# A change to a kernel

A Trainium2 kernel in Tile for eight cores. Each change is traced through the code before it is run; then its result is given, and at the end why.

## The inputs

From the reference program:

~~~python
kernel_name = 'mk_adj_preln_d1_adj_r2_c4dc38'
_drawn_inputs = setup_float32
def setup_float32(seed: int=0):
    np.random.seed(seed)
    _w = jnp.asarray
    def _rec_inputs():
        import jax
        import jax.numpy as jnp
        _gk = jax.random.key(0)
        x = 7.22e-05 + 1 * jax.random.normal(jax.random.fold_in(_gk, 1), (64, 128, 128), jnp.float32)
        _w = (1.0 + jnp.arange(128, dtype=jnp.float32)) ** (-0.5)
        _w = _w / _w.mean()
        _pij = jnp.clip(0.0625 * _w[:, None] * _w[None, :], 0.0, 1.0)
        _a = jax.random.uniform(jax.random.fold_in(_gk, 2), (64, 128, 128)) < _pij
        _af = _a.astype(jnp.float32)
        adj = _af
        _nm = jnp.ones((64, 128), dtype=bool)
        nodemask = jnp.where(_nm, 1.0, 0.0).astype(jnp.float32)
        return (x, adj, nodemask)
    x, adj, nodemask = _rec_inputs()
    def _L0_gnn_setup():
        import jax, jax.numpy as jnp
        import numpy as np
        B, N, D, C, L = (64, 256, 128, 128, 5)
        EDGE_P = 0.02
        def _gru_cell(m, h, w_ih, w_hh, b_ih, b_hh):
            gi = m @ w_ih.T + b_ih
            gh = h @ w_hh.T + b_hh
            i_r, i_z, i_n = jnp.split(gi, 3, axis=-1)
            h_r, h_z, h_n = jnp.split(gh, 3, axis=-1)
            r = jax.nn.sigmoid(i_r + h_r)
            z = jax.nn.sigmoid(i_z + h_z)
            n = jnp.tanh(i_n + r * h_n)
            return (1.0 - z) * n + z * h
        key = jax.random.key(0)
        ks = jax.random.split(key, 8)
        x = jax.random.normal(ks[0], (B, N, D), dtype=jnp.float32)
        adj = (jax.random.uniform(ks[1], (B, N, N)) < EDGE_P).astype(jnp.float32)
        mask = jnp.ones((B, N), dtype=jnp.float32)
        s = 1.0 / np.sqrt(C).astype(np.float32)
        weight = jax.random.uniform(ks[2], (L, C, C), minval=-s, maxval=s, dtype=jnp.float32)
        w_ih = jax.random.uniform(ks[3], (3 * C, C), minval=-s, maxval=s, dtype=jnp.float32)
        w_hh = jax.random.uniform(ks[4], (3 * C, C), minval=-s, maxval=s, dtype=jnp.float32)
        b_ih = jax.random.uniform(ks[5], (3 * C,), minval=-s, maxval=s, dtype=jnp.float32)
        b_hh = jax.random.uniform(ks[6], (3 * C,), minval=-s, maxval=s, dtype=jnp.float32)
        return dict(x=x, adj=adj, mask=mask, weight=weight, w_ih=w_ih, w_hh=w_hh, b_ih=b_ih, b_hh=b_hh)
    _L0_gnn_all = _L0_gnn_setup()
    _L0_gnn_in = {k: v for k, v in _L0_gnn_all.items() if k in ('weight', 'w_ih', 'w_hh', 'b_ih', 'b_hh')}
    del _L0_gnn_all
    return {'x': x, 'adj': adj, 'nodemask': nodemask, 'L0_gnn_weight': _L0_gnn_in['weight'], 'L0_gnn_w_ih': _L0_gnn_in['w_ih'], 'L0_gnn_w_hh': _L0_gnn_in['w_hh'], 'L0_gnn_b_ih': _L0_gnn_in['b_ih'], 'L0_gnn_b_hh': _L0_gnn_in['b_hh']}
def setup_float32(seed=0):
    import zlib
    import numpy as np
    out = dict(_drawn_inputs(seed))
    spreads = {}
    factors = {}
    for name, (base, spread) in spreads.items():
        noise = np.random.default_rng([zlib.crc32(name.encode()), seed]).standard_normal(out[name].shape)
        drawn = base * np.exp(spread * noise) if base else spread * noise
        out[name] = jnp.asarray(drawn.astype(out[name].dtype))
    for name, factor in factors.items():
        out[name] = (out[name] * factor).astype(out[name].dtype)
    return out
def setup_inputs():
    return {k: jnp.asarray(v).astype(jnp.bfloat16) for k, v in setup_float32(0).items()}
~~~

## The kernel

This version passes the check below.

~~~python
import concourse.tile as tile
from concourse import mybir, masks
from concourse.libnrt import ArmIdentity
from concourse.kernels.custom_comms.operand import get_peer_info
ACT = mybir.ActivationFunctionType
ALU = mybir.AluOpType
BF = mybir.dt.bfloat16
F32 = mybir.dt.float32
ENG = mybir.EngineType
SH = ("core_a", "core_b", "hbm")
def input_shard_spec():
    return {"x": (SH, None, None), "adj": (SH, None, None), "nodemask": (SH, None)}
def chip_pas(arm):
    base = arm.logical - arm.logical % 8
    by_logical = {ArmIdentity(k, n=128).logical: ArmIdentity(k, n=128).pa for k in range(128)}
    return [by_logical[base + r] for r in range(8)]
ORDER = """
bs0:D ve0:D bs2:D pow0:P dm:PE dm:PE dm:PE dm:PE dm:PE dm:PE dm:PE dm:PE dm:PE dm:PE whT:PE ap00:D ve2:P
ap01:D dm:PE dm:PE dm:PE dm:PE dm:PE dm:PE dm:PE tr0:PE whC:A pow2:P bs1:D ve1:P ev0:A wiT:PE a010:D pow1:P
ap20:D sm:PE dm:PE m00:PE ap21:D tr2:PE bs3:D ap11:D za00:PE ap10:D wiC:A a012:P mc00:A ra00:PE ag00:PE smc:A
ev2:A m02:PE tr1:PE hn00:PE ac00:A gz00:PE mc02:A a011:D ev1:D gr00:PE sz00:A ag02:PE ve3:P pow3:P sr00:A
m01:PE gi00:PE a013:P ap30:D mc01:A hn02:PE ac02:D ra02:PE ap31:D gr02:PE u00:P za02:PE sr02:A t00:D tr3:PE
gz02:PE ag01:PE na00:PE sz02:A n00:A gi02:PE ev3:D ra01:PE ac01:D t02:D m03:PE za01:PE gr01:PE v00:D mc03:A
gz01:PE hn01:PE sr01:A w00:P h00:D sz01:A ag03:PE na02:PE u02:P gi01:PE ac03:D ra03:PE m10:PE n02:A gr03:PE
za03:PE t01:D gz03:PE na01:PE w02:P mc10:A sr03:A ag10:PE hn03:PE sz03:A u01:P n01:A gi03:PE v02:D h02:D
za10:PE m12:PE ac10:D t03:D mc12:A gz10:PE v01:D w01:P ra10:PE gr10:PE ag12:PE na03:PE h01:D ac12:D hn10:PE
sz10:A gi10:PE m11:PE za12:PE sr10:A gz12:PE w03:P ra12:PE n03:A gr12:PE u03:P u10:P mc11:A t10:D sz12:A v03:D
hn12:PE ag11:PE h03:D ac11:D na10:PE gi12:PE w10:P sr12:A za11:PE t12:D w12:P m13:PE n10:A ra11:PE gz11:PE
hn11:PE u12:P v10:D gr11:PE mc13:A sz11:A sr11:A h10:D ag13:PE na12:PE gi11:PE ra13:PE ac13:D n12:A m20:PE
mc20:A za13:PE gr13:PE t11:D v12:D gz13:PE hn13:PE sr13:A w11:P ag20:PE na11:PE sz13:A gi13:PE n11:A h12:D
ac20:D u11:P ra20:PE m22:PE t13:D gr20:PE za20:PE mc22:A v11:D gz20:PE ag22:PE h11:D u13:P na13:PE w13:P
hn20:PE gi20:PE sr20:A sz20:A n13:A m21:PE ac22:D ra22:PE t20:D gr22:PE za22:PE mc21:A v13:D gz22:PE hn22:PE
ag21:PE sr22:A na20:PE h13:D ac21:D gi22:PE sz22:A m23:PE n20:A mc23:A u20:P t22:D v20:D za21:PE gz21:PE w20:P
ra21:PE w22:P gr21:PE ag23:PE sz21:A h20:D na22:PE sr21:A hn21:PE ac23:D n22:A gi21:PE u22:P m30:PE za23:PE
gz23:PE ra23:PE t21:D mc30:A gr23:PE v22:D ag30:PE h22:D sz23:A na21:PE hn23:PE gi23:PE w21:P sr23:A ac30:D
u21:P m32:PE ra30:PE gr30:PE t23:D n21:A za30:PE u23:P hn30:PE mc32:A sr30:A v21:D gz30:PE sz30:A gi30:PE
na23:PE ag32:PE ra32:PE n23:A h21:D m31:PE t30:D mc31:A w23:P u30:P za32:PE na30:PE ac32:D v23:D hn32:PE
gr32:PE n30:A h23:D ag31:PE gz32:PE gi32:PE hn31:PE ac31:D m33:PE sr32:A ra31:PE sz32:A gr31:PE w30:P za31:PE
v30:D t32:D h30:D mc33:A w32:P gz31:PE ag33:PE sr31:A sz31:A ac33:D na32:PE gi31:PE t31:D m40:PE n32:A mc40:A
za33:PE gz33:PE u32:P ra33:PE gr33:PE v32:D sz33:A hn33:PE ag40:PE h32:D sr33:A ac40:D na31:PE gi33:PE u31:P
m42:PE za40:PE t33:D n31:A gz40:PE ra40:PE gr40:PE hn40:PE v31:D mc42:A ag42:PE na33:PE w31:P sz40:A gi40:PE
h31:D sr40:A ac42:D za42:PE m41:PE ra42:PE t40:D n33:A gz42:PE gr42:PE mc41:A u33:P hn42:PE sz42:A w33:P
gi42:PE sr42:A ag41:PE na40:PE y40:P v33:D u40:D h33:D ac41:D ra41:PE m43:PE za41:PE gr41:PE w40:P t42:D
gz41:PE y42:P n40:A mc43:A hn41:PE v40:D sr41:A gi41:PE u42:P px0:PE na42:PE sz41:A n42:A w42:D h40:D ag43:PE
po0:PE ra43:PE za43:PE t41:D na41:PE px2:PE o0:A ac43:D y41:P hn43:PE snd0:P v42:D h42:D gr43:PE gz43:PE n41:A
gi43:PE w41:P sr43:A po2:PE u41:D o2:A v41:D t43:D h41:D sz43:A px1:PE na43:PE po1:PE n43:A y43:D snd2:P o1:A
w43:P u43:D v43:D h43:D px3a:PE px3b:PE po3b:PE snd1:P po3a:PE o3a:D o3b:A snd3:P
"""
def kernel(tc, ins, outs):
    nc = tc.nc
    with (
        tc.sbuf_pool(name="const", bufs=1) as cp,
        tc.sbuf_pool(name="work", bufs=4) as wp,
        tc.psum_pool(name="ps", bufs=2) as pp,
    ):
        ident = cp.tile([128, 128], BF, name="ident")
        masks.make_identity(nc, ident[:])
        ev = [cp.tile([128, 7, 256], BF, name=f"ev{g}") for g in range(4)]
        with tc.collective(replica_groups=[list(range(8))], shared_outs=[e[:] for e in ev], sems=4) as cc:
            body(tc, nc, cc, cp, wp, pp, ev, ident, ins, outs[0])
def body(tc, nc, cc, cp, wp, pp, ev, ident, ins, out):
    x, adj, mask = ins["x"], ins["adj"], ins["nodemask"]
    W, wih, whh = ins["L0_gnn_weight"], ins["L0_gnn_w_ih"], ins["L0_gnn_w_hh"]
    bih, bhh = ins["L0_gnn_b_ih"], ins["L0_gnn_b_hh"]
    B, L, NG, GB = 8, 5, 4, 2
    SPLIT = True
    C = GB * 128
    xr = cp.tile([128, NG, GB, 128], BF, name="xr")
    at = cp.tile([128, B, 128], BF, name="at")
    a01 = cp.tile([128, B, 128], BF, name="a01")
    wt = cp.tile([128, L, 128], BF, name="wt")
    wi = cp.tile([128, 3, 128], BF, name="wi")
    wh = cp.tile([128, 3, 128], BF, name="wh")
    wiT = cp.tile([128, 384], BF, name="wiT")
    whT = cp.tile([128, 384], BF, name="whT")
    sm = cp.tile([2, 384], BF, name="sm")
    ones = cp.tile([2, 1], BF, name="ones")
    smT = cp.tile([128, 4], F32, name="smT")
    warm = cp.tile([128, 1], F32, name="warm")
    wz = cp.tile([128, 512], BF, name="wz")
    mkb = cp.tile([128, B * 128], BF, name="mkb")
    stats = cp.tile([128, NG, GB, 6], F32, name="stats")
    mv = cp.tile([128, NG, GB, 2], F32, name="mv")
    rstd = cp.tile([128, NG, GB], F32, name="rstd")
    ve = cp.tile([128, NG, GB], F32, name="ve")
    nmr = cp.tile([128, NG, GB], F32, name="nmr")
    nhalf = cp.tile([128, B], F32, name="nhalf")
    h0 = cp.tile([128, NG, GB, 128], BF, name="h0")
    ot = [cp.tile([128, GB, 128], BF, name=f"ot{g}") for g in range(NG)]
    b_in, b_hn = smT[:, 2:3], smT[:, 3:4]
    xv = x.rearrange("(n b) j c -> n (b j) c", n=NG).rearrange("n (p s) c -> p n s c", s=GB)
    nc.vector.memset(wz[:], 0.0)
    nc.vector.memset(ones[:], 1.0)
    nc.sync.dma_start(out=xr[:, 0], in_=xv[:, 0])
    nc.scalar.dma_start(out=wh[:], in_=whh.rearrange("(p s) c -> p s c", s=3))
    nc.sync.dma_start(out=xr[:, 1:4], in_=xv[:, 1:4])
    nc.scalar.activation(warm[:], wz[:, 0:1], ACT.Sigmoid)
    nc.scalar.dma_start(out=wt[:, 0, :], in_=W[0])
    nc.sync.dma_start(out=sm[0:1, :], in_=bih.rearrange("(o p) -> o p", o=1))
    nc.scalar.dma_start(out=wi[:], in_=wih.rearrange("(p s) c -> p s c", s=3))
    nc.sync.dma_start(out=sm[1:2, :], in_=bhh.rearrange("(o p) -> o p", o=1))
    for b in range(0, B, GB):
        nc.sync.dma_start(out=at[:, b : b + GB, :], in_=adj[b : b + GB].rearrange("b i j -> i b j"))
    nc.sync.dma_start(out=wt[:, 1:3, :], in_=W[1:3].rearrange("l d e -> d l e"))
    nc.sync.dma_start(out=wt[:, 3:5, :], in_=W[3:5].rearrange("l d e -> d l e"))
    nc.sync.dma_start(out=mkb[:], in_=mask[:, :].flatten().partition_broadcast(128))
    V = {"D": nc.vector, "P": nc.gpsimd}
    E = {}
    def acopy(e, dst, src):
        if e == "A":
            nc.scalar.copy(dst, src)
        else:
            nc.vector.tensor_copy(dst, src)
    nc.gpsimd.memset(nhalf[:], -0.5)
    dmb = []
    def e_dm(e):
        if not dmb:
            dmb.append(pp.tile([128, C], F32, name="pw", tag="rz", bufs=2))
        nc.tensor.matmul(dmb[0][:], wz[:, 0:128], wz[:, 0:C], start=True, stop=True)
    E["dm"] = e_dm
    def ma(n, dt):
        return pp.tile([128, n], dt, name="ma", tag="ma", bufs=4)[:]
    def mm(out, lhs, rhs, start, stop):
        nc.tensor.matmul(out, lhs, rhs, start=start, stop=stop)
    def split(v, s):
        return v.rearrange("p (s c) -> p s c", s=s)
    def weights(nm, src, dst):
        box = {}
        def e_t(e):
            box["pt"] = split(ma(384, BF), 3)
            for s in range(3):
                nc.tensor.transpose(box["pt"][:, s, :], src[:, s, :], ident[:])
        def e_c(e):
            acopy(e, dst[:].rearrange("c (p s) -> c p s", s=3), box["pt"].rearrange("c s p -> c p s"))
        E[nm + "T"], E[nm + "C"] = e_t, e_c
    weights("wh", wh, whT)
    weights("wi", wi, wiT)
    bx0 = {}
    def e_sm(e):
        p = bx0["p"] = ma(4, F32)
        mm(p[:, 0:1], sm[:, 0:128], ones[:, 0:1], True, False)
        mm(p[:, 1:2], sm[:, 128:256], ones[:, 0:1], False, False)
        mm(p[:, 2:3], sm[0:1, 256:384], ones[0:1, 0:1], False, False)
        mm(p[:, 3:4], sm[:, 256:384], ident[0:2, 1:2], False, True)
    def e_smc(e):
        acopy(e, smT[:], bx0["p"])
    E["sm"], E["smc"] = e_sm, e_smc
    hs = {}
    def newh(g):
        hs[g] = wp.tile([128, C], BF, name=f"h{g}", tag=f"h{g}", bufs=3)
        return hs[g]
    def startup(g):
        def e_bs(e):
            for s in range(GB):
                nc.vector.bn_stats(stats[:, g, s, :], xr[:, g, s, :])
            for s in range(GB):
                nc.vector.bn_aggr(mv[:, g, s, :], stats[:, g, s, :])
        E[f"bs{g}"] = e_bs
        E[f"ve{g}"] = lambda e: V[e].tensor_scalar(ve[:, g, :], mv[:, g, :, 1], 1e-5, None, op0=ALU.add)
        def e_nm(e):
            if e == "D":
                nc.vector.scalar_tensor_tensor(nmr[:, g, :], mv[:, g, :, 0], -1.0, rstd[:, g, :], op0=ALU.mult, op1=ALU.mult)
            else:
                nc.gpsimd.tensor_scalar(nmr[:, g, :], mv[:, g, :, 0], -1.0, None, op0=ALU.mult)
                nc.gpsimd.tensor_mul(nmr[:, g, :], nmr[:, g, :], rstd[:, g, :])
        E[f"nm{g}"] = e_nm
        E[f"pow{g}"] = lambda e: nc.gpsimd.tensor_tensor(rstd[:, g, :], ve[:, g, :], nhalf[:, 0:GB], op=ALU.pow)
        def e_ap(e, s):
            if e == "A":
                nc.scalar.activation(h0[:, g, s, :], xr[:, g, s, :], ACT.Relu, bias=nmr[:, g, s : s + 1], scale=rstd[:, g, s : s + 1])
            else:
                nc.vector.tensor_scalar(h0[:, g, s, :], xr[:, g, s, :], mv[:, g, s, 0:1], rstd[:, g, s : s + 1],
                                        op0=ALU.subtract, op1=ALU.mult)
        for s in range(GB):
            E[f"ap{g}{s}"] = lambda e, s=s: e_ap(e, s)
        box = {}
        def e_tr(e):
            box["pt"] = split(ma(C, BF), GB)
            for s in range(GB):
                nc.tensor.transpose(box["pt"][:, s, :], h0[:, g, s, :], ident[:])
        def e_ev(e):
            src = box["pt"].rearrange("c s p -> c p s")
            dst = newh(g)[:].rearrange("c (p s) -> c p s", s=GB)
            if e == "A":
                nc.scalar.activation(dst, src, ACT.Relu)
            else:
                nc.vector.tensor_scalar(dst, src, 0.0, None, op0=ALU.max)
        E[f"tr{g}"], E[f"ev{g}"] = e_tr, e_ev
        gs = slice(g * GB, (g + 1) * GB)
        def e_a01(e):
            if e == "D":
                nc.vector.tensor_scalar(a01[:, gs, :], at[:, gs, :], 0.0, None, op0=ALU.not_equal)
            else:
                nc.gpsimd.tensor_scalar(a01[:, gs, :], at[:, gs, :], 0.0, 0.0, op0=ALU.is_equal, op1=ALU.is_equal)
        E[f"a01{g}"] = e_a01
    def layer(l, g):
        bx = {}
        k = f"{l}{g}"
        def T(nm):
            bx[nm] = wp.tile([128, C], BF, name=nm, bufs=6)
            return bx[nm][:]
        def e_m(e):
            bx["h"] = hs[g]
            bx["pm"] = ma(C, F32)
            for b in range(GB):
                nc.tensor.matmul(bx["pm"][:, b * 128 : (b + 1) * 128], bx["h"][:, b * 128 : (b + 1) * 128],
                                 wt[:, l, :], start=True, stop=True)
        def e_ag(e):
            bx["pa"] = ma(C, F32)
            for b in range(GB):
                nc.tensor.matmul(bx["pa"][:, b * 128 : (b + 1) * 128], bx["m"][:, b * 128 : (b + 1) * 128],
                                 a01[:, g * GB + b, :], start=True, stop=True)
        def e_ra(e):
            bx["pr"] = pp.tile([128, C], F32, name="pr", tag="rz", bufs=2)
            mm(bx["pr"][:], whT[:, 0:128], hs[g][:], True, False)
        def e_za(e):
            bx["pz"] = pp.tile([128, C], F32, name="pz", tag="rz", bufs=2)
            mm(bx["pz"][:], whT[:, 128:256], hs[g][:], True, False)
        def e_hn(e):
            bx["hi"] = pp.tile([128, 2, C], F32, name="phi", tag="hi", bufs=2)
            mm(bx["hi"][:, 0, :], whT[:, 256:384], hs[g][:], True, True)
        E["m" + k], E["ag" + k], E["ra" + k], E["za" + k], E["hn" + k] = e_m, e_ag, e_ra, e_za, e_hn
        E["mc" + k] = lambda e: acopy(e, T("m"), bx["pm"])
        E["ac" + k] = lambda e: acopy(e, T("a"), bx["pa"])
        E["gr" + k] = lambda e: mm(bx["pr"][:], wiT[:, 0:128], bx["a"][:], False, True)
        E["gz" + k] = lambda e: mm(bx["pz"][:], wiT[:, 128:256], bx["a"][:], False, True)
        E["gi" + k] = lambda e: mm(bx["hi"][:, 1, :], wiT[:, 256:384], bx["a"][:], True, False)
        E["sr" + k] = lambda e: nc.scalar.activation(T("r"), bx["pr"][:], ACT.Sigmoid, bias=smT[:, 0:1])
        E["sz" + k] = lambda e: nc.scalar.activation(T("z"), bx["pz"][:], ACT.Sigmoid, bias=smT[:, 1:2])
        E["t" + k] = lambda e: nc.vector.scalar_tensor_tensor(
            T("t"), bx["hi"][:, 0, :], b_hn, bx["r"][:], op0=ALU.add, op1=ALU.mult)
        E["na" + k] = lambda e: mm(bx["hi"][:, 1, :], ident[:], bx["t"][:], False, True)
        gm = slice(g * C, (g + 1) * C)
        E["y" + k] = lambda e: V[e].tensor_mul(T("z2"), bx["z"][:], mkb[:, gm])
        if l == L - 1:
            E["u" + k] = lambda e: V[e].tensor_sub(T("u"), mkb[:, gm], bx["z2"][:])
        else:
            E["u" + k] = lambda e: V[e].tensor_scalar(T("u"), bx["z"][:], -1.0, 1.0, op0=ALU.mult, op1=ALU.add)
        E["w" + k] = lambda e: V[e].tensor_mul(T("w"), bx["z2" if l == L - 1 else "z"][:], hs[g][:])
        E["n" + k] = lambda e: nc.scalar.activation(T("n"), bx["hi"][:, 1, :], ACT.Tanh, bias=b_in)
        E["v" + k] = lambda e: V[e].tensor_mul(T("v"), bx["u"][:], bx["n"][:])
        E["h" + k] = lambda e: V[e].tensor_add(newh(g)[:], bx["v"][:], bx["w"][:])
    def own(g):
        return ot[g][:].rearrange("p s c -> p (s c)")
    def dst(g):
        return out.rearrange("(r n b) j c -> n r (b j c)", r=8, n=NG)[g].rearrange("r (p f) -> p r f", p=128)
    seq = [int(w[3]) for w in ORDER.split() if w.startswith("snd")]
    def send(g):
        for arm in tc.SwitchCoreId([ENG.Pool], n=128):
            pas = chip_pas(arm)
            me = arm.logical % 8
            if me != 0:
                peer = get_peer_info(pas[me], pas[0])
                cc.remote_dma(ev[g][:, me - 1, :], own(g), remote_sem=cc.sems[g], pid=peer.peer_pid,
                              routing_id=peer.peer_routing_id, dma_engine_mask=peer.peer_dma_mask)
            elif g == seq[0]:
                cc.wait_entry_barrier(synchronizes=[t[:] for t in ev])
    def receive():
        for arm in tc.SwitchCoreId([ENG.Pool, ENG.SP], n=128):
            pas = chip_pas(arm)
            if arm.logical % 8 != 0:
                continue
            total = sum(get_peer_info(pas[r], pas[0]).peer_dma_mask.bit_count() for r in range(1, 8))
            def mine(g):
                nc.sync.dma_start(out=dst(g)[:, 0, :], in_=own(g))
            mine(seq[0])
            for n, g in enumerate(seq):
                if n + 1 < NG:
                    mine(seq[n + 1])
                cc.wait_inc(cc.sems[g], total, acquire=[ev[g][:]])
                nc.sync.dma_start(out=dst(g)[:, 1:8, :], in_=ev[g][:])
    def finish(g):
        bx = {}
        last = SPLIT and g == NG - 1
        def e_px(e, b):
            if last:
                bx[b] = ma(128, F32)
                mm(bx[b], ident[:], xr[:, g, b], True, False)
            else:
                bx[b] = split(ma(C, F32), GB)
                mm(bx[b], ident[:], xr[:, g], True, False)
        def e_po(e, b):
            hv = hs[g][:].rearrange("c (p s) -> c s p", s=GB)
            if last:
                mm(bx[b], hv[:, b, :], ident[:], False, True)
            else:
                for s in range(GB):
                    mm(bx[b][:, s, :], hv[:, s, :], ident[:], False, s == GB - 1)
        def e_o(e, b):
            acopy(e, ot[g][:, b] if last else ot[g][:], bx[b])
        for b, sb in enumerate(("a", "b") if last else ("",)):
            E[f"px{g}{sb}"] = lambda e, b=b: e_px(e, b)
            E[f"po{g}{sb}"] = lambda e, b=b: e_po(e, b)
            E[f"o{g}{sb}"] = lambda e, b=b: e_o(e, b)
        E[f"snd{g}"] = lambda e: send(g)
    for g in range(NG):
        startup(g)
        finish(g)
        for l in range(L):
            layer(l, g)
    with tc.manual_schedule(engines={ENG.PE, ENG.Activation, ENG.DVE, ENG.Pool}):
        for item in ORDER.split():
            name, e = item.split(":")
            E[name](e)
        receive()
~~~

## The check

Each version is built for the chip and then run in the instruction-level simulator with its race detector on. The run must end, and the outputs must be finite and agree with the reference within bounds. A version can fail by a data race, a semaphore race, a deadlock, NaN or inf, wrong values, a read of memory that it has not written, or a refusal by the build. The simulator fills memory that was never written with NaN and refuses most reads of bytes that still belong to an earlier tile. Tile gives a tile its slot at its first write; tiles of one tag take their slots in the order in which the code first writes them, while other ready work may be reordered; a deadlock over slots is found when the kernel is built. The race detector takes semaphore waits and drains, with what follows from them, as order. Queue order serves between TensorE's matmuls and transposes, except in the row-tile case below; on another engine it does not order a compute instruction's write after an earlier compute instruction's read, whatever the distance. It also counts as data races, when nothing orders them, two engines on one PSUM bank and 32-partition quadrant, reads included; two matmuls from different row tiles of one tiling mode into one bank and quadrant; and two Pool instructions in which different Q7 cores both read or both write the same 16 partitions, the cores being counted from each operand's start partition. A wait on an engine's compute instruction covers its earlier compute instructions. Most reads of SBUF or PSUM bytes last written under another tensor's name are refused, padding included.

## Change 1, to the kernel above

~~~diff
--- before.py
+++ after.py
@@ -18,33 +18,33 @@
 bs0:D ve0:D bs2:D pow0:P dm:PE dm:PE dm:PE dm:PE dm:PE dm:PE dm:PE dm:PE dm:PE dm:PE whT:PE ap00:D ve2:P
 ap01:D dm:PE dm:PE dm:PE dm:PE dm:PE dm:PE dm:PE tr0:PE whC:A pow2:P bs1:D ve1:P ev0:A wiT:PE a010:D pow1:P
 ap20:D sm:PE dm:PE m00:PE ap21:D tr2:PE bs3:D ap11:D za00:PE ap10:D wiC:A a012:P mc00:A ra00:PE ag00:PE smc:A
-ev2:A m02:PE tr1:PE hn00:PE ac00:A gz00:PE mc02:A a011:D ev1:D gr00:PE sz00:A ag02:PE ve3:P pow3:P sr00:A
-m01:PE gi00:PE a013:P ap30:D mc01:A hn02:PE ac02:D ra02:PE ap31:D gr02:PE u00:P za02:PE sr02:A t00:D tr3:PE
-gz02:PE ag01:PE na00:PE sz02:A n00:A gi02:PE ev3:D ra01:PE ac01:D t02:D m03:PE za01:PE gr01:PE v00:D mc03:A
-gz01:PE hn01:PE sr01:A w00:P h00:D sz01:A ag03:PE na02:PE u02:P gi01:PE ac03:D ra03:PE m10:PE n02:A gr03:PE
-za03:PE t01:D gz03:PE na01:PE w02:P mc10:A sr03:A ag10:PE hn03:PE sz03:A u01:P n01:A gi03:PE v02:D h02:D
-za10:PE m12:PE ac10:D t03:D mc12:A gz10:PE v01:D w01:P ra10:PE gr10:PE ag12:PE na03:PE h01:D ac12:D hn10:PE
-sz10:A gi10:PE m11:PE za12:PE sr10:A gz12:PE w03:P ra12:PE n03:A gr12:PE u03:P u10:P mc11:A t10:D sz12:A v03:D
-hn12:PE ag11:PE h03:D ac11:D na10:PE gi12:PE w10:P sr12:A za11:PE t12:D w12:P m13:PE n10:A ra11:PE gz11:PE
-hn11:PE u12:P v10:D gr11:PE mc13:A sz11:A sr11:A h10:D ag13:PE na12:PE gi11:PE ra13:PE ac13:D n12:A m20:PE
-mc20:A za13:PE gr13:PE t11:D v12:D gz13:PE hn13:PE sr13:A w11:P ag20:PE na11:PE sz13:A gi13:PE n11:A h12:D
-ac20:D u11:P ra20:PE m22:PE t13:D gr20:PE za20:PE mc22:A v11:D gz20:PE ag22:PE h11:D u13:P na13:PE w13:P
-hn20:PE gi20:PE sr20:A sz20:A n13:A m21:PE ac22:D ra22:PE t20:D gr22:PE za22:PE mc21:A v13:D gz22:PE hn22:PE
-ag21:PE sr22:A na20:PE h13:D ac21:D gi22:PE sz22:A m23:PE n20:A mc23:A u20:P t22:D v20:D za21:PE gz21:PE w20:P
-ra21:PE w22:P gr21:PE ag23:PE sz21:A h20:D na22:PE sr21:A hn21:PE ac23:D n22:A gi21:PE u22:P m30:PE za23:PE
-gz23:PE ra23:PE t21:D mc30:A gr23:PE v22:D ag30:PE h22:D sz23:A na21:PE hn23:PE gi23:PE w21:P sr23:A ac30:D
-u21:P m32:PE ra30:PE gr30:PE t23:D n21:A za30:PE u23:P hn30:PE mc32:A sr30:A v21:D gz30:PE sz30:A gi30:PE
-na23:PE ag32:PE ra32:PE n23:A h21:D m31:PE t30:D mc31:A w23:P u30:P za32:PE na30:PE ac32:D v23:D hn32:PE
-gr32:PE n30:A h23:D ag31:PE gz32:PE gi32:PE hn31:PE ac31:D m33:PE sr32:A ra31:PE sz32:A gr31:PE w30:P za31:PE
-v30:D t32:D h30:D mc33:A w32:P gz31:PE ag33:PE sr31:A sz31:A ac33:D na32:PE gi31:PE t31:D m40:PE n32:A mc40:A
-za33:PE gz33:PE u32:P ra33:PE gr33:PE v32:D sz33:A hn33:PE ag40:PE h32:D sr33:A ac40:D na31:PE gi33:PE u31:P
-m42:PE za40:PE t33:D n31:A gz40:PE ra40:PE gr40:PE hn40:PE v31:D mc42:A ag42:PE na33:PE w31:P sz40:A gi40:PE
-h31:D sr40:A ac42:D za42:PE m41:PE ra42:PE t40:D n33:A gz42:PE gr42:PE mc41:A u33:P hn42:PE sz42:A w33:P
-gi42:PE sr42:A ag41:PE na40:PE y40:P v33:D u40:D h33:D ac41:D ra41:PE m43:PE za41:PE gr41:PE w40:P t42:D
-gz41:PE y42:P n40:A mc43:A hn41:PE v40:D sr41:A gi41:PE u42:P px0:PE na42:PE sz41:A n42:A w42:D h40:D ag43:PE
-po0:PE ra43:PE za43:PE t41:D na41:PE px2:PE o0:A ac43:D y41:P hn43:PE snd0:P v42:D h42:D gr43:PE gz43:PE n41:A
-gi43:PE w41:P sr43:A po2:PE u41:D o2:A v41:D t43:D h41:D sz43:A px1:PE na43:PE po1:PE n43:A y43:D snd2:P o1:A
-w43:P u43:D v43:D h43:D px3a:PE px3b:PE po3b:PE snd1:P po3a:PE o3a:D o3b:A snd3:P
+ev2:A dm:PE m02:PE tr1:PE hn00:PE ac00:A gz00:PE mc02:A a011:D ev1:D gr00:PE sz00:A ag02:PE ve3:P pow3:P
+sr00:A m01:PE gi00:PE a013:P ap30:D mc01:A hn02:PE ac02:D ra02:PE ap31:D gr02:PE u00:P za02:PE sr02:A t00:D
+tr3:PE gz02:PE ag01:PE na00:PE sz02:A n00:A gi02:PE ev3:D ra01:PE ac01:D t02:D m03:PE za01:PE gr01:PE v00:D
+mc03:A gz01:PE hn01:PE sr01:A w00:P h00:D sz01:A ag03:PE na02:PE u02:P gi01:PE ac03:D ra03:PE m10:PE n02:A
+gr03:PE za03:PE t01:D gz03:PE na01:PE w02:P mc10:A sr03:A ag10:PE hn03:PE sz03:A u01:P n01:A gi03:PE v02:D
+h02:D za10:PE m12:PE ac10:D t03:D mc12:A gz10:PE v01:D w01:P ra10:PE gr10:PE ag12:PE na03:PE h01:D ac12:D
+hn10:PE sz10:A gi10:PE m11:PE za12:PE sr10:A gz12:PE w03:P ra12:PE n03:A gr12:PE u03:P u10:P mc11:A t10:D
+sz12:A v03:D hn12:PE ag11:PE h03:D ac11:D na10:PE gi12:PE w10:P sr12:A za11:PE t12:D w12:P m13:PE n10:A
+ra11:PE gz11:PE hn11:PE u12:P v10:D gr11:PE mc13:A sz11:A sr11:A h10:D ag13:PE na12:PE gi11:PE ra13:PE ac13:D
+n12:A m20:PE mc20:A za13:PE gr13:PE t11:D v12:D gz13:PE hn13:PE sr13:A w11:P ag20:PE na11:PE sz13:A gi13:PE
+n11:A h12:D ac20:D u11:P ra20:PE m22:PE t13:D gr20:PE za20:PE mc22:A v11:D gz20:PE ag22:PE h11:D u13:P na13:PE
+w13:P hn20:PE gi20:PE sr20:A sz20:A n13:A m21:PE ac22:D ra22:PE t20:D gr22:PE za22:PE mc21:A v13:D gz22:PE
+hn22:PE ag21:PE sr22:A na20:PE h13:D ac21:D gi22:PE sz22:A m23:PE n20:A mc23:A u20:P t22:D v20:D za21:PE
+gz21:PE w20:P ra21:PE w22:P gr21:PE ag23:PE sz21:A h20:D na22:PE sr21:A hn21:PE ac23:D n22:A gi21:PE u22:P
+m30:PE za23:PE gz23:PE ra23:PE t21:D mc30:A gr23:PE v22:D ag30:PE h22:D sz23:A na21:PE hn23:PE gi23:PE w21:P
+sr23:A ac30:D u21:P m32:PE ra30:PE gr30:PE t23:D n21:A za30:PE u23:P hn30:PE mc32:A sr30:A v21:D gz30:PE
+sz30:A gi30:PE na23:PE ag32:PE ra32:PE n23:A h21:D m31:PE t30:D mc31:A w23:P u30:P za32:PE na30:PE ac32:D
+v23:D hn32:PE gr32:PE n30:A h23:D ag31:PE gz32:PE gi32:PE hn31:PE ac31:D m33:PE sr32:A ra31:PE sz32:A gr31:PE
+w30:P za31:PE v30:D t32:D h30:D mc33:A w32:P gz31:PE ag33:PE sr31:A sz31:A ac33:D na32:PE gi31:PE t31:D m40:PE
+n32:A mc40:A za33:PE gz33:PE u32:P ra33:PE gr33:PE v32:D sz33:A hn33:PE ag40:PE h32:D sr33:A ac40:D na31:PE
+gi33:PE u31:P m42:PE za40:PE t33:D n31:A gz40:PE ra40:PE gr40:PE hn40:PE v31:D mc42:A ag42:PE na33:PE w31:P
+sz40:A gi40:PE h31:D sr40:A ac42:D za42:PE m41:PE ra42:PE t40:D n33:A gz42:PE gr42:PE mc41:A u33:P hn42:PE
+sz42:A w33:P gi42:PE sr42:A ag41:PE na40:PE y40:P v33:D u40:D h33:D ac41:D ra41:PE m43:PE za41:PE gr41:PE
+w40:P t42:D gz41:PE y42:P n40:A mc43:A hn41:PE v40:D sr41:A gi41:PE u42:P px0:PE na42:PE sz41:A n42:A w42:D
+h40:D ag43:PE po0:PE ra43:PE za43:PE t41:D na41:PE px2:PE o0:A ac43:D y41:P hn43:PE snd0:P v42:D h42:D gr43:PE
+gz43:PE n41:A gi43:PE w41:P sr43:A po2:PE u41:D o2:A v41:D t43:D h41:D sz43:A px1:PE na43:PE po1:PE n43:A
+y43:D snd2:P o1:A w43:P u43:D v43:D h43:D px3a:PE px3b:PE po3b:PE snd1:P po3a:PE o3a:D o3b:A snd3:P
 """
 def kernel(tc, ins, outs):
     nc = tc.nc
~~~

### Trace

1. The diff has one hunk, inside the `ORDER` string. After `ev2:A` one item is added, `dm:PE`, ahead of `m02:PE`. Every later line is re-wrapped. The item calls `e_dm`, which touches the PSUM tile `dmb[0]` (tag `rz`, `bufs=2`), the constant `wz`, and the TensorE queue. No tile shape, semaphore, pool size or function body is altered.

2. Re-wrap. Did any item move or vanish? The old line `ev2:A m02:PE tr1:PE hn00:PE ac00:A gz00:PE mc02:A a011:D ev1:D gr00:PE sz00:A ag02:PE ve3:P pow3:P sr00:A` becomes the same items with `dm:PE` second and `sr00:A` pushed to the next line. A middle stretch, `n12:A m20:PE mc20:A za13:PE gr13:PE t11:D v12:D`, reads the same in both. The tail `px3a:PE px3b:PE po3b:PE snd1:P po3a:PE o3a:D o3b:A snd3:P` is the same. The `snd` items still come as 0, 2, 1, 3, so `seq` and the sends are as before. What remains is the one added item.

3. Operand legality of the added matmul. `nc.tensor.matmul(dmb[0][:], wz[:, 0:128], wz[:, 0:C], start=True, stop=True)` with C = 256 gives a [128, 256] fp32 output, 1024 bytes per partition, inside one 2 KiB bank. `wz` is written by `nc.vector.memset(wz[:], 0.0)` before any matmul and is never overwritten. The operands are bf16 in SBUF with 128 partitions. Nothing here is refused, and no new tile is requested, because `if not dmb:` is false after the first call. PSUM space is thus unchanged: four banks for `ma`, two for `rz` and two for `hi` (2 × 256 × 4 = 2048 bytes each), eight in all.

4. Which tiles share the tag `rz`, and in what order are they first written? The first is `dmb[0]`, at the first `dm:PE` in the opening line of `ORDER`. In the third line the items on TensorE run `sm:PE dm:PE m00:PE tr2:PE za00:PE ra00:PE ag00:PE`, with other engines between them. `e_za` creates `bx["pz"]` with tag `rz` and writes it at `za00`. `e_ra` creates `bx["pr"]` with tag `rz` and writes it at `ra00`. So the first writes are: tile 1 `dmb[0]`, tile 2 `pz00`, tile 3 `pr00`. With `bufs=2`, tile 1 takes one slot, tile 2 takes the other, and tile 3 must wait until one of them is released.

5. The text before the change, by hand. The last use of `dmb[0]` is the `dm:PE` just before `m00:PE`. That is earlier on TensorE than `za00` and `ra00`, so the release of `dmb[0]` needs only work already issued. `ra00` takes that slot. Later `sz00:A` reads `pz00` and `sr00:A` reads `pr00`, which frees both for `ra02` and `za02`.

6. The text after the change. Does the added `dm` come after `ra00`? Yes: `ra00:PE ag00:PE smc:A` ends the line, and `ev2:A dm:PE m02:PE` begins the next. The new last accessor of `dmb[0]` is therefore this `dm`, two TensorE items after `ra00`. A tile is released only once all of its accessors are done, so `dmb[0]` holds its slot until the new `dm` has run.

7. Can `ra00` have the slot of `pz00` instead? `pz00` is accessed by `za00`, then `E["gz" + k]`, which accumulates `wiT` times `bx["a"]`, then `E["sz" + k]`, which reads it on ScalarE. In `ORDER`, `gz00:PE` stands after `dm:PE m02:PE tr1:PE hn00:PE ac00:A`, and `sz00:A` stands later still. `gz00` is on TensorE behind `ra00`; it also needs `ac00`, which needs `ag00`, again behind `ra00`. So `pz00` cannot be released until after `ra00`.

8. Could the scheduler lift the added `dm` above `ra00`? It has no data dependence on anything but `wz` and the earlier `dm` writes, so on a free schedule it would be ready. The loop is inside `tc.manual_schedule(engines={ENG.PE, ENG.Activation, ENG.DVE, ENG.Pool})`, which names TensorE, and the items are emitted in the order of `ORDER`. TensorE's instruction order is thus the written order. The Trainium skill's TensorE page speaks of LDWEIGHTS being pulled ahead of matmuls in flight, while matmuls themselves start and complete in program order; that gives the later `dm` no way past a blocked `ra00`.

9. The cycle is then closed: `ra00` waits for a slot of `rz`; one slot is held by `dmb[0]` until the added `dm`, which is behind `ra00` on TensorE; the other is held by `pz00` until `sz00`, which needs `gz00`, also behind `ra00`. No third slot exists, since every tile of the tag is made with `bufs=2`. Neither holder can let go first.

10. Would a race or a wrong value come sooner? Were the slot handed over regardless, the added `dm` with `start=True` would overwrite the partial sum of `pr00` with zeros before `gr00`, which would lose the `whT` product of the r gate. That would need the slot to be given away while an access to `dmb[0]` is still pending, and the release rule in step 6 excludes it. A race is excluded for the same reason: no two tiles hold one bank together.

11. Remaining neighbours on TensorE. `m02` writes an `ma` tile and reads `hs[2]` from `ev2`; the added item changes neither. The `ma` rotation has the same order of first writes as before, and so has `hi`. No other place adds a fault.

12. Weighing. The fault in step 9 holds on every schedule that respects the written TensorE order, and slot cycles are found when the kernel is built, before any value is computed. The forecast is a deadlock over the `rz` slots at `ra00`. The remaining doubt is only whether the builder would treat the late write to `dmb[0]` in some other manner.

Verdict before the run: it deadlocks (chance of passing: 4 in 100).

### Result

The version deadlocked.

~~~text
concourse.bass_interp.DeadlockException: Deadlock detected!
Tile pr_239 (needed by I-240, InstMatmult from kernel.py::124) is waiting for a slot of tag 'rz' of pool 'ps' (bufs=2); all of that tag's slots are held by pw_170, pz_232.
If the tiles on a line above must be live at the same time, raise bufs= for their tag or give some of them another tag.
Core 0, ins I-242, InstMatmult from kernel.py::211 deadlocked waiting for instruction I-240, InstMatmult from kernel.py::124 to start in instruction I-242
Core 0, ins I-243, InstMatmult from kernel.py::211 deadlocked waiting for instruction I-242, InstMatmult from kernel.py::211 to start in instruction I-243
Core 0, ins I-247, InstMatmult from kernel.py::119 deadlocked waiting for instruction I-243, InstMatmult from kernel.py::211 to start in instruction I-247
Core 0, ins I-249, InstMatmult from kernel.py::206 deadlocked waiting for instruction I-242, InstMatmult from kernel.py::211 to start in instruction I-249
Core 0, ins I-249, InstMatmult from kernel.py::206 deadlocked waiting for instruction I-247, InstMatmult from kernel.py::119 to start in instruction I-249
Core 0, ins I-250, InstMatmult from kernel.py::206 deadlocked waiting for instruction I-249, InstMatmult from kernel.py::206 to start in instruction I-250
Core 0, ins I-250, InstMatmult from kernel.py::206 deadlocked waiting for instruction I-242, InstMatmult from kernel.py::211 to start in instruction I-250
Core 0, ins I-252, InstMatmult from kernel.py::180 deadlocked waiting for instruction I-250, InstMatmult from kernel.py::206 to start in instruction I-252
Core 0, ins I-252, InstMatmult from kernel.py::180 deadlocked waiting for instruction I-249, InstMatmult from kernel.py::206 to start in instruction I-252
Core 0, ins I-253, InstMatmult from kernel.py::180 deadlocked waiting for instruction I-249, InstMatmult from kernels/tile_own_4
~~~

## Trying a fix

Step 9 already found this: `pr_239` is `pr00`, awaited by I-240 on line 124; holder `pw_170` is `dmb[0]`, holder `pz_232` is `pz00`. The added `dm:PE` needs a PSUM tile that no longer spans `ra00`, without moving the item; the message is cut at its end.

~~~diff
--- before.py
+++ after.py
@@ -113,9 +113,6 @@
             nc.vector.tensor_copy(dst, src)
     nc.gpsimd.memset(nhalf[:], -0.5)
-    dmb = []
     def e_dm(e):
-        if not dmb:
-            dmb.append(pp.tile([128, C], F32, name="pw", tag="rz", bufs=2))
-        nc.tensor.matmul(dmb[0][:], wz[:, 0:128], wz[:, 0:C], start=True, stop=True)
+        nc.tensor.matmul(ma(C, F32), wz[:, 0:128], wz[:, 0:C], start=True, stop=True)
     E["dm"] = e_dm
     def ma(n, dt):
~~~

Each `dm` now takes its own `ma` tile, releasable after that matmul, so `rz` holds only gate tiles. The new risk is the four `ma` slots. At the added `dm`, only `ag00` needs a later release, through `ac00`; `wiC`, `mc00`, `smc` and `ev2` precede it on ScalarE. At `tr2`, the held tiles are `wiT`, `sm`, `m00` and `tr2`, which just fit. PSUM stays at eight banks, so a pass is likely. Chance of passing: 93 in 100.

The patched version passed the check.

The pass confirms that the `rz` cycle is gone and that four `ma` slots still suffice; the patched version was not run on a chip. The patch cures the fault and keeps the added `dm:PE` in its place. It gives up the private reuse of one `rz` tile: each `dm` now takes a turn in the `ma` rotation and may wait there.

## Why change 1 failed

The deciding rule is that a tile holds its slot through its last access, while a new tile of the tag needs a slot at its first write. It rests on the stated slot behaviour and on the message. In the first kernel the last `dm:PE` stood just before `m00:PE`, ahead of both `za00` and `ra00`, so the slot of `dmb[0]` was free in time.

On a chip. The build stops while the instructions are being ordered, so no program exists and nothing reaches a chip.

The trace in hindsight. The forecast was right. Steps 6, 7 and 9 decided it, and they hold.

Step 8 rested on unseen builder behaviour, that `tc.manual_schedule` keeps TensorE in written order. The waits printed in the message bear it out. The doubt left in step 12, whether a late write to `dmb[0]` is treated differently, is settled too: that tile is listed as holding a slot. The patched version leaves the `dm:PE` where change 1 put it and passes, so its place in `ORDER` was a fault only together with the shared tile.

To carry over. When an item in a hand-written order reuses a tile made earlier, find that tile's new last access and check that no first write of its tag that must come before that access, by the order of one engine or through waits across engines, needs the slot; filler matmuls count as accesses.
